# Cross-engine ordering around PSUM bank 7 in the attention layer's target-score matmuls

A Trainium2 kernel in raw Bass, reviewed for correctness before it was run.

## The reference

~~~python
import numpy as np
import jax
import jax.numpy as jnp
def _softmax(x, axis=-1):
    return jax.nn.softmax(x, axis=axis)
def _gelu(x):
    return jax.nn.gelu(x, approximate=True)
def _silu(x):
    return jax.nn.silu(x)
def _sigmoid(x):
    return jax.nn.sigmoid(x)
def _layernorm(x, axis=-1, eps=1e-05):
    m = jnp.mean(x, axis=axis, keepdims=True)
    v = jnp.var(x, axis=axis, keepdims=True)
    return (x - m) / jnp.sqrt(v + eps)
def _scatter_add(tgt, idx, src, axis=0):
    return tgt.at[idx].add(src)
def _segment_sum(src, seg, n):
    return jax.ops.segment_sum(src, seg, n)
kernel_name = 'mk_adj_preln_d2_adj_r2_c76716'
def setup_inputs(seed: int=0):
    np.random.seed(seed)
    _w = jnp.asarray
    def _rec_inputs():
        import jax
        import jax.numpy as jnp
        _gk = jax.random.key(seed)
        x = -0.000929 + 1 * jax.random.normal(jax.random.fold_in(_gk, 1), (4096, 128), jnp.float32)
        _a = jax.random.bernoulli(jax.random.fold_in(_gk, 2), 0.00195312, (4096, 4096))
        _a = jnp.logical_or(_a, jnp.swapaxes(_a, -1, -2))
        _a = jnp.logical_or(_a, jnp.eye(4096, dtype=bool))
        adj = _a.astype(jnp.int32)
        return (x, adj)
    x, adj = _rec_inputs()
    def _L0_gnn_setup():
        import jax, jax.numpy as jnp
        import numpy as np
        from jax import lax
        N = 4096
        D = 128
        CHUNK = 128
        key = jax.random.key(seed)
        k1, k2 = jax.random.split(key)
        x = jax.random.normal(k1, (N, D), dtype=jnp.float32)
        adj = jax.random.randint(k2, (N, N), 0, 2, dtype=jnp.int32)
        return {'x': x, 'adj': adj}
    _L0_gnn_all = _L0_gnn_setup()
    _L0_gnn_in = {k: v for k, v in _L0_gnn_all.items() if k in ()}
    del _L0_gnn_all
    def _L1_gnn_setup():
        import jax, jax.numpy as jnp
        import numpy as np
        N = 4096
        D_IN = 128
        D_OUT = 128
        ALPHA = 0.2
        NEG = -9000000000000000.0
        key = jax.random.key(seed)
        k1, k2, k3, k4 = jax.random.split(key, 4)
        input = jax.random.normal(k1, (N, D_IN), dtype=jnp.float32)
        adj = jax.random.randint(k2, (N, N), 0, 2, dtype=jnp.int32)
        lim_w = 1.414 * np.sqrt(6.0 / (D_IN + D_OUT))
        W = jax.random.uniform(k3, (D_IN, D_OUT), jnp.float32, -lim_w, lim_w)
        lim_a = 1.414 * np.sqrt(6.0 / (2 * D_OUT + 1))
        a = jax.random.uniform(k4, (2 * D_OUT, 1), jnp.float32, -lim_a, lim_a)
        return {'input': input, 'adj': adj, 'W': W, 'a': a}
    _L1_gnn_all = _L1_gnn_setup()
    _L1_gnn_in = {k: v for k, v in _L1_gnn_all.items() if k in ('W', 'a')}
    del _L1_gnn_all
    return {'x': x, 'adj': adj, 'L1_gnn_W': _L1_gnn_in['W'], 'L1_gnn_a': _L1_gnn_in['a']}
def reference(x, adj, L1_gnn_W, L1_gnn_a):
    import jax
    import jax.numpy as jnp
    def _L0_gnn_ref(x, adj):
        import jax, jax.numpy as jnp
        import numpy as np
        from jax import lax
        N = 4096
        D = 128
        CHUNK = 128
        n, d = x.shape
        neg = jnp.finfo(x.dtype).min
        adj_chunks = adj.reshape(n // CHUNK, CHUNK, n)
        def step(carry, a):
            mask = a != 0
            masked = jnp.where(mask[:, :, None], x[None, :, :], neg)
            m = jnp.max(masked, axis=1)
            has_nbr = jnp.any(mask, axis=1)
            out = jnp.where(has_nbr[:, None], m, jnp.zeros((), x.dtype))
            return (carry, out)
        _, out = lax.scan(step, None, adj_chunks)
        return out.reshape(n, d)
    def _L1_gnn_ref(input, adj, W, a):
        import jax, jax.numpy as jnp
        import numpy as np
        N = 4096
        D_IN = 128
        D_OUT = 128
        ALPHA = 0.2
        NEG = -9000000000000000.0
        h = input @ W
        a1 = a[:D_OUT, 0]
        a2 = a[D_OUT:, 0]
        e = (h @ a1)[:, None] + (h @ a2)[None, :]
        e = jnp.where(e > 0, e, ALPHA * e)
        e = jnp.where(adj > 0, e, NEG)
        attention = jax.nn.softmax(e, axis=1)
        h_prime = attention @ h
        return jax.nn.elu(h_prime)
    h = jnp.maximum(_layernorm(x, axis=-1), 0.0)
    x = x + _L0_gnn_ref(h, adj)
    h = jnp.maximum(_layernorm(x, axis=-1), 0.0)
    x = x + _L1_gnn_ref(h, adj, L1_gnn_W, L1_gnn_a)
    return x
_drawn_inputs = setup_inputs
def setup_inputs(seed=0):
    import zlib
    import numpy as np
    out = dict(_drawn_inputs(seed))
    spreads = {}
    factors = {}
    for name, (base, spread) in spreads.items():
        noise = np.random.default_rng([zlib.crc32(name.encode()), seed]).standard_normal(out[name].shape)
        drawn = base * np.exp(spread * noise) if base else spread * noise
        out[name] = jnp.asarray(drawn.astype(out[name].dtype))
    for name, factor in factors.items():
        out[name] = (out[name] * factor).astype(out[name].dtype)
    return out
~~~

## The kernel before

This version failed with a data race:

~~~text
PsumBankConflict: PSUM bank conflict (core 0): PE WRITE(bank7) and the earlier DVE READ(bank7) both use PSUM bank 7, partitions 0-31, and nothing orders them: the earlier instruction is DVE instruction #906 and engine PE is only synchronized with DVE instructions through #904. Two engines may not access one 2048-byte PSUM bank within the same 32-partition quadrant at the same time, reads included and whether or not their bytes overlap (here partitions 0-127 on DVE and 0-127 on PE): the bank is one single-ported RAM per partition and the hardware does not arbitrate. On trn2 the NEFF runs to completion and NRT reports TRAINIUM_NC_ERROR_TYPE_PSUM_COLLISION (NRT_EXEC_COMPLETED_WITH_ERR, code 1004), a colliding read can return corrupted data and a colliding Activation or DVE write is mostly dropped; measured for every pairing of a PE write, an Activation read or write and a DVE read or write in one block, clean across quadrants and across banks. Order the two with a semaphore wait, or put them on different banks. (neuron-cc's scheduler fences such pairs, in a pass concourse does not run; Tile serializes the accesses to each PSUM bank.)
[cut]
~~~

Parts that the change does not touch are left out, as marked.

~~~python
import math
import concourse.bass as bass
from concourse import mybir
from contextlib import ExitStack
F32, F16, I32, U16 = mybir.dt.float32, mybir.dt.float16, mybir.dt.int32, mybir.dt.uint16
ALU, ACT, AX = mybir.AluOpType, mybir.ActivationFunctionType, mybir.AxisListType
P = 128
N = 4096
D = 128
C = N // P
TI = 512
TILES = N // TI
ROWS = TI // P
PAIR = 2
STEPS = C // PAIR
UNIT = 4
UNITS = STEPS // UNIT
UCOLS = UNIT * PAIR * P
W = PAIR * TI
MARK = 1024.0
HSCALE = 4096.0
QUAD = 4
SUBSETS = 1 << QUAD
GROUPS = C // QUAD
WORDS = GROUPS * P
SLOTS = 8
NG = 3
LATE = 4
MID = 64.5
EPS = 1e-5
FAR = 2.0 ** 93
ALPHA = 0.2
TINY = 1e-18
STEEP_LOG = 32.0
STEEP = math.exp(STEEP_LOG)
def gnn_two_layers(nc, x, adj, w, a, out):
    ctx = ExitStack()
    with ctx:
        def sb(name, shape, dt, at=None):
            return (at or ctx).enter_context(nc.sbuf_tensor(name, shape, dt))
# ... lines 41 to 45 left out
        edge_units = nc.dram_tensor("edge_units", (TILES * UNITS * P, UNIT * W), F16).ap()
        subset_max = nc.dram_tensor("subset_max", (SUBSETS * WORDS, D), F32).ap()
        w_in, x1_in = ctx.enter_context(nc.semaphore("w_in")), ctx.enter_context(nc.semaphore("x1_in"))
# ... lines 49 to 68 left out
def prepare(nc, x_rows, w, a, w_sb, a12, w_in, hs, h_hi, h_lo, ident_h, ident32, order_w, bit_w, word):
    ctx = ExitStack()
    with ctx:
        xs = ctx.enter_context(nc.sbuf_tensor("xs", [P, C, D], F32))
        diff_i = ctx.enter_context(nc.sbuf_tensor("diff_i", [P, P], I32))
        diff = ctx.enter_context(nc.sbuf_tensor("diff", [P, P], F32))
        word_i = ctx.enter_context(nc.sbuf_tensor("word_i", [P, GROUPS, P], I32))
        stats = ctx.enter_context(nc.sbuf_tensor("ln1_stats", [P, C, 6], F32))
        mom = ctx.enter_context(nc.sbuf_tensor("ln1_mom", [P, C, 2], F32))
        std = ctx.enter_context(nc.sbuf_tensor("ln1_std", [P, C], F32))
        rstd = ctx.enter_context(nc.sbuf_tensor("ln1_rstd", [P, C], F32))
        eps = ctx.enter_context(nc.sbuf_tensor("ln1_eps", [P, 1], F32))
        sem = lambda name: ctx.enter_context(nc.semaphore(name))
# ... lines 82 to 84 left out
        G = C // 4
# ... lines 86 to 144 left out
def neighbour_max(nc, adj, x_rows, edge_units, subset_max, hs, x1_in, h_hi, h_lo, ident_h, ident32, order_w, bit_w, word,
                  best, left, entry, found):
    ctx = ExitStack()
    with ctx:
        sb = lambda name, shape, dt: ctx.enter_context(nc.sbuf_tensor(name, shape, dt))
        ps = lambda name, shape, dt: ctx.enter_context(nc.psum_tensor(name, shape, dt))
        sem = lambda name: ctx.enter_context(nc.semaphore(name))
        ALL = TILES * STEPS
        LAG = 10
        RESTS = 6
        KEEP = 2
        KEPT = 3
        STAGES = 4
        LOADS = ALL // KEEP
        AHEAD = 4
        KCOLS = KEEP * PAIR * P
# ... lines 161 to 194 left out
        CHAINS = ((3, 1, 2), (7, 3, 4), (15, 7, 8), (11, 3, 8), (5, 1, 4), (13, 5, 8), (6, 2, 4), (14, 6, 8), (9, 1, 8), (10, 2, 8), (12, 4, 8))
        SINGLES = {1: 0, 2: 1, 4: 2, 8: 3}
# ... lines 197 to 201 left out
        with nc.Block() as block:
# ... lines 203 to 382 left out
            def _(dve):
                V = nc.vector
# ... lines 385 to 431 left out
                V.memset(neg[:, :], 1.0 - MARK)
                V.memset(mid[:, :], MARK - MID)
                V.memset(ones[:, :], 1.0)
                V.memset(ones_h[:, :], 1.0).then_inc(consts_made, 1)
                split(0)
                for g in range(ALL):
                    q, p = g // STEPS, g % STEPS
                    if g + 1 < ALL:
                        split(g + 1)
                    for k in range(2):
                        take(g, k)
                    if g < len(CHAINS):
                        join(g)
                    if p == 0 and q >= 1:
                        fold(q - 1)
                    n, i = (g - STEPS - 2) // QUAD, (g - STEPS - 2) % QUAD
                    if n >= 0 and i == 0:
                        search(n)
                    if n >= 0 and i == 1:
                        name(n)
                    n, i = (g - STEPS - 2 - LAG) // QUAD, (g - STEPS - 2 - LAG) % QUAD
                    if n >= 0 and i < 3:
                        halve(n, i)
                fold(TILES - 1)
                for n in range((ALL - 1 - STEPS - 2) // QUAD + 1, C):
                    search(n)
                    name(n)
                dve.wait_ge(entry_ready, C)
                V.tensor_reduce(over[:, 0:1], tops[:, :, SLOTS - 1], AX.X, ALU.max).then_inc(topped, 1)
                dve.wait_ge(topped, C + 1)
                V.tensor_scalar(over[:, 1:2], over[:, 0:1], float(WORDS), None, ALU.is_ge).then_inc(over_ready, 1)
                for n in range((ALL - 1 - STEPS - 2 - LAG) // QUAD + 1, C - LATE):
                    for i in range(3):
                        halve(n, i)
                dve.wait_ge(summed, 1)
                V.tensor_scalar(flag[:, :], key_ps[0:1, 0:1], 0.5, None, ALU.is_gt).then_inc(flag_ready, 1)
                dve.wait_ge(flag_ready, 1)
                redo = dve.value_load(flag[0:1, 0:1], min_val=0, max_val=1)
                with dve.If(redo > 0):
                    dve.wait_ge(folded, 2 * TILES)
                    with dve.Fori(0, TILES) as q:
                        V.memset(acc[:, 0, 0, :], 0.0).then_inc(again_max, 1)
                        with dve.Fori(0, C) as c:
                            V.sem_inc(again_go, 1)
                            wait_apart(dve, again_in, (q * C + c + 1) * 16, passed_dve)
                            with dve.Fori(0, P // 2) as e:
                                for k in range(2):
                                    last = V.tensor_scalar(first[:, 0, k * TI:(k + 1) * TI], edge_t[:, 0, 0:TI], ident32[:, bass.ds(e * 2 + k, 1)], None,
                                                           ALU.mult)
                                last.then_inc(again_sel, 1)
                                wait_apart(dve, again_pick, (q * C + c) * (P // 2) + e + 1, passed_dve)
                                wait_apart(dve, again_max, q * (C * (P // 2) + 3) + c * (P // 2) + e + 1, passed_dve)
                                V.tensor_tensor(acc[:, 0, 0, :], pick_ps[0][:, :], acc[:, 0, 0, :], ALU.max).then_inc(again_max, 1)
                        wait_apart(dve, again_max, q * (C * (P // 2) + 3) + C * (P // 2) + 1, passed_dve)
                        V.tensor_tensor(acc[:, 0, 0, 0:TI], acc[:, 0, 0, 0:TI], acc[:, 0, 0, TI:W], ALU.max).then_inc(again_max, 1)
                        wait_apart(dve, again_max, q * (C * (P // 2) + 3) + C * (P // 2) + 2, passed_dve)
                        V.tensor_tensor(best[:, bass.ds(q * TI, TI)], best[:, bass.ds(q * TI, TI)], acc[:, 0, 0, 0:TI], ALU.max).then_inc(again_max, 1)
                        wait_apart(dve, again_max, (q + 1) * (C * (P // 2) + 3), passed_dve)
                dve.end_ifs()
def finish(nc, adj, edge_units, subset_max, out_rows, w_sb, a12, w_in, ident32, best, left, entry, found, x1, x1_in):
    ctx = ExitStack()
    with ctx:
        sb = lambda name, shape, dt: ctx.enter_context(nc.sbuf_tensor(name, shape, dt))
        ps = lambda name, shape, dt: ctx.enter_context(nc.psum_tensor(name, shape, dt))
        sem = lambda name: ctx.enter_context(nc.semaphore(name))
        GR = C // ROWS
        LAST = GR - 1
        PARTS = ((0, 4), (4, LAST), (LAST, GR))
        EDGES = 4
        WEIGHTS = 6
        ALL = TILES * C
        PER = UNIT * PAIR
        h = sb("h1", [P, C, D], F32)
        h_t = sb("h1_t", [P, N], F32)
        wh = sb("wh", [P, C, D + 1], F32)
        edges = sb("edges", [P, EDGES, UNIT * W], F16)
        weight = sb("weight", [P, WEIGHTS, TI], F32)
        limit = sb("limit", [P, 2, TI], F32)
        slope = sb("slope", [P, C], F32)
        gain = sb("gain", [P, C], F32)
        w_t = sb("w_t", [P, D], F32)
        a_wide = sb("a_wide", [P, 2 * D], F32)
        wa = sb("wa", [P, 2 * D], F32)
        tops = sb("target_tops", [P, 4], F32)
        shifts = sb("target_shifts", [P, 2], F32)
        stats, mom = sb("ln2_stats", [P, C, 6], F32), sb("ln2_mom", [P, C, 2], F32)
        var, rstd, shift = sb("ln2_var", [P, C], F32), sb("ln2_rstd", [P, C], F32), sb("ln2_shift", [P, C], F32)
        square, std, eps = sb("ln2_square", [P, C], F32), sb("ln2_std", [P, C], F32), sb("ln2_eps", [P, 1], F32)
        den = sb("den", [P, C], F32)
        rden = sb("rden", [P, C], F32)
        att = sb("att", [P, 2, ROWS, D], F32)
        low = sb("low", [P, 2, ROWS, D], F32)
        ones = sb("ones1", [P, P], F32)
        least = sb("least", [P, 3], F32)
        flag = sb("flag1", [1, 1], I32)
        source = sb("source", [P, C], F32)
        top = sb("top", [P, 2], F32)
        banks = [ps(f"bank{i}", [P, 512], F32) for i in range(8)]
        out_ps = lambda q, b: banks[q % 2 * ROWS + b]
        small_ps = banks[7]
        wt_ps, wa_ps, t_ps, turn_ps, spread_ps = (small_ps[:, 0:D], small_ps[:, D:3 * D], small_ps[:, 3 * D:3 * D + C], small_ps[0:1, 0:P],
                                                  small_ps[:, 3 * D + C:3 * D + C + 1])
        RING = ["col0", "col1", "col2", "col3", "col4", "col5", "col6", "wh0", "wh1", "wh2", "wh3", "wh4", "wh5", "wh6", "row7", "col7", "wh7", "source1"]
        ring = lambda name: banks[4 + RING.index(name) % 3]
        gathered = [sem(f"late_gathered{i}") for i in range(NG)]
        halved, reduced = sem("late_halved"), sem("late_reduced")
        rows_put, joined, x1_made, wide_made = sem("rows_put"), sem("joined"), sem("x1_made"), sem("wide_made")
        small_put, small_took = sem("small_put"), sem("small_took")
        mom_made, std_made, scaled, step = sem("mom_made"), sem("std_made"), sem("ln2_scaled"), sem("ln2_step")
        h_made, col_put, col_took = sem("h_made"), sem("col_put"), sem("col_took")
        t_put, t_top, t_turned, t_all, t_spread, shifted = (sem("target_" + e) for e in ("put", "top", "turned", "all", "spread", "shifted"))
        curves = sem("curves_made")
        source_put, limited, capped = sem("source_put"), sem("limited"), sem("capped")
        wh_put, wh_made, wh_last = sem("wh_put"), sem("wh_made"), sem("wh_last")
        edge_in = [sem(f"edge_in{i}") for i in range(EDGES)]
        made, mixed, den_made, rden_made, normed = sem("made"), sem("mixed"), sem("den_made"), sem("rden_made"), sem("normed")
        low_made, low_exp, kept_made, summed_up, finished = sem("low_made"), sem("low_exp"), sem("kept_made"), sem("summed_up"), sem("finished")
        stored = [sem(f"stored{i}") for i in range(2)]
        last_low, last_sum, last_done, last_stored = (sem("last_" + e) for e in ("low", "sum", "done", "stored"))
        least_made, summed, flag_made = sem("least_made"), sem("summed"), sem("flag_made")
        redo_put, redo_took, redo_wh, redo_go, redo_in, redo_step, redo_shift, redo_exp, redo_turn, redo_move, redo_mix, redo_low, redo_lexp, redo_done, redo_out = (
            sem("redo_" + e) for e in ("put", "took", "wh", "go", "in", "step", "shift", "exp", "turn", "move", "mix", "low", "lexp", "done", "out"))
        passed_sp, passed_pe, passed_act, passed_dve = (sem("passed_" + e) for e in ("sp", "pe", "act", "dve"))
        group = lambda t, g: t[:, g * 512:(g + 1) * 512]
        score = edges[:, 0:2, :].rearrange("p u n -> p (u n)").bitcast(F32)
        rows_i = edges[:, 2:4, :].rearrange("p u n -> p (u n)").bitcast(I32)
        rows_f = edges[:, 2:4, :].rearrange("p u n -> p (u n)").bitcast(F32)
        target = h[:, :, :].rearrange("p c d -> p (c d)")
        with nc.Block() as block:
            @block.sync
            def _(sp):
                for m in range(TILES * UNITS):
                    if m >= EDGES:
                        sp.wait_ge(made, (m - EDGES + 1) * PER)
                    sp.dma_start(edges[:, m % EDGES, :], edge_units[m * P:(m + 1) * P, :]).then_inc(edge_in[m % EDGES], 16)
                q = TILES - 1
                sp.wait_ge(last_done, 1)
                sp.dma_start(out_rows[:, q * ROWS:(q + 1) * ROWS, :], low[:, q % 2, :, :]).then_inc(last_stored, 16)
                sp.wait_ge(last_stored, 16)
                sp.wait_ge(stored[0], 16 * (TILES // 2))
                sp.wait_ge(stored[1], 16 * (TILES // 2 - 1))
                sp.wait_ge(flag_made, 1)
                redo = sp.value_load(flag[0:1, 0:1], min_val=0, max_val=1)
                with sp.If(redo > 0):
                    with sp.Fori(0, C) as r:
                        wait_apart(sp, redo_go, r + 1, passed_sp)
                        sp.dma_start(rows_i, adj[bass.ds(r * P, P), :]).then_inc(redo_in, 16)
                        wait_apart(sp, redo_done, r + 1, passed_sp)
                        sp.dma_start(out_rows[:, bass.ds(r, 1), :], low[:, 0, 0:1, :]).then_inc(redo_out, 16)
                    sp.wait_ge(redo_out, 16 * C)
                sp.end_ifs()
            @block.gpsimd
            def _(pool):
                def cut(q):
                    if q >= 2:
                        pool.wait_ge(stored[q % 2], 16 * (q // 2))
                    pool.wait_ge(normed, (q + 1) * ROWS)
                    al, ll = att[:, q % 2, :, :], low[:, q % 2, :, :]
                    nc.gpsimd.tensor_scalar(ll, al, 0.0, None, ALU.min).then_inc(low_made, 1)
                    nc.gpsimd.tensor_scalar(al, al, 0.0, -1.0, ALU.max, ALU.add).then_inc(kept_made, 1)
                    pool.wait_ge(kept_made, q + 1)
                    nc.gpsimd.tensor_tensor(al, al, x1[:, q * ROWS:(q + 1) * ROWS, :], ALU.add).then_inc(summed_up, 1)
                    pool.wait_ge(summed_up, q + 1)
                    pool.wait_ge(low_exp, q + 1)
                    nc.gpsimd.tensor_tensor(ll, ll, al, ALU.add).then_inc(finished, 1)
                    pool.wait_ge(finished, q + 1)
                    nc.gpsimd.dma_start(out_rows[:, q * ROWS:(q + 1) * ROWS, :], ll).then_inc(stored[q % 2], 16)
                for n in range(C - LATE, C):
                    at = n - (C - LATE)
                    if at >= NG:
                        pool.wait_ge(reduced, at - NG + 1)
                    for s in range(SLOTS):
                        nc.gpsimd.indirect_dma_start(found[:, n % NG, s, :], None, subset_max,
                                                     bass.IndirectOffsetOnAxis(entry[:, n, s:s + 1], 0)).then_inc(gathered[at % NG], 16)
                for q in range(TILES - 1):
                    cut(q)
            @block.tensor
            def _(pe):
                def rows(g):
                    if g == LAST:
                        pe.wait_ge(wh_made, RING_WH["row7"])
                    elif g >= 4:
                        pe.wait_ge(joined, g - 3)
                    to = ring("row7") if g == LAST else banks[g % 4]
                    for c in range(ROWS):
                        last = nc.tensor.transpose(to[:, c * P:(c + 1) * P], best[:, (g * ROWS + c) * P:(g * ROWS + c + 1) * P], ident32[:, :])
                    last.then_inc(rows_put, 1)
                def columns(g):
                    if g == LAST:
                        pe.wait_ge(wh_made, RING_WH["col7"])
                    elif g == 3:
                        pe.wait_ge(col_took, 1)
                    elif g >= 4:
                        pe.wait_ge(col_took, g - 2)
                    pe.wait_ge(h_made, (g + 1) * ROWS)
                    for c in range(ROWS):
                        last = nc.tensor.transpose(ring(f"col{g}")[:, c * P:(c + 1) * P], h[:, g * ROWS + c, :], ident32[:, :])
                    last.then_inc(col_put, 1)
                def targets(g):
                    pe.wait_ge(col_took, g + 1)
                    for c in range(g * ROWS, (g + 1) * ROWS):
                        last = nc.tensor.matmul(t_ps[:, c:c + 1], h_t[:, c * P:(c + 1) * P], wa[:, 0:1], start=True, stop=True)
                    last.then_inc(t_put, 1)
                def sources(q):
                    if q == 0:
                        pe.wait_ge(joined, 4)
                        to = banks[3]
                    elif q == 1:
                        pe.wait_ge(joined, GR)
                        to = ring("source1")
                    else:
                        pe.wait_ge(normed, (q - 1) * ROWS)
                        to = out_ps(q, ROWS - 1)
                    nc.tensor.matmul(to[:, :], wa[:, D:2 * D], group(h_t, q), start=True, stop=True).then_inc(source_put, 1)
                def project(g):
                    if g == 0:
                        pe.wait_ge(col_took, 5)
                    elif g == 1:
                        pe.wait_ge(col_took, 6)
                    elif g == 2:
                        pe.wait_ge(col_took, 7)
                    elif g == LAST:
                        pe.wait_ge(col_took, LAST + 1)
                        pe.wait_ge(wh_made, RING_WH["wh7"])
                    else:
                        pe.wait_ge(wh_made, (g - 2) * ROWS)
                    for c in range(g * ROWS, (g + 1) * ROWS):
                        last = nc.tensor.matmul(ring(f"wh{g}")[:, c % ROWS * D:(c % ROWS + 1) * D], h_t[:, c * P:(c + 1) * P], w_sb[:, :], start=True, stop=True)
                    last.then_inc(wh_put, 1)
                def mix(n):
                    q, c = n // C, n % C
                    pe.wait_ge(made, n + 1)
                    if q == 0:
                        pe.wait_ge(wh_made, c + 1)
                        if c % ROWS == 0:
                            pe.wait_ge(wh_last, 2 if c == LAST * ROWS else 1)
                    if c == 0:
                        if q == 0:
                            pe.wait_ge(joined, LAST)
                        elif q == 1:
                            pe.wait_ge(wh_made, C)
                            pe.wait_ge(curves, 2)
                            pe.wait_ge(t_all, 2)
                        else:
                            pe.wait_ge(normed, (q - 1) * ROWS)
                        pe.wait_ge(limited, q + 1)
                    for b in range(ROWS):
                        last = nc.tensor.matmul(out_ps(q, b)[:, 0:D + 1], weight[:, n % WEIGHTS, b * P:(b + 1) * P], wh[:, c, :],
                                                start=c == 0, stop=c == C - 1)
                    last.then_inc(mixed, 1)
                RING_WH = {"row7": 5 * ROWS, "col7": 6 * ROWS, "wh7": 7 * ROWS}
                for g in range(4):
                    rows(g)
                pe.wait_ge(w_in, 48)
                nc.tensor.transpose(wt_ps, w_sb[:, :], ident32[:, :]).then_inc(small_put, 1)
                pe.wait_ge(small_took, 1)
                pe.wait_ge(wide_made, 2)
                nc.tensor.matmul(wa_ps, w_t[:, :], a_wide[:, :], start=True, stop=True).then_inc(small_put, 1)
                for g in range(4, LAST):
                    rows(g)
                pe.wait_ge(small_took, 2)
                for g in range(4):
                    columns(g)
                    targets(g)
                pe.wait_ge(t_top, 1)
                nc.tensor.transpose(turn_ps, tops[:, 0:1], ident32[:, :]).then_inc(t_turned, 1)
                sources(0)
                pe.wait_ge(t_all, 1)
                nc.tensor.matmul(spread_ps, ones[0:1, :], tops[0:1, 1:2], start=True, stop=True).then_inc(t_spread, 1)
                for g in range(4, LAST):
                    columns(g)
                    targets(g)
                for g in range(4):
                    project(g)
                for n in range(ALL):
                    mix(n)
                    q, c = n // C, n % C
                    if q == 0:
                        if c in (3, 7, 11):
                            project(4 + c // 4)
                        if c == 13:
                            rows(LAST)
                        if c == LAST * ROWS - 2:
                            columns(LAST)
                            targets(LAST)
                        if c == LAST * ROWS - 1:
                            project(LAST)
                            sources(1)
                    elif c == 8 and q + 1 < TILES:
                        sources(q + 1)
                pe.wait_ge(least_made, 2)
                pe.wait_ge(normed, C - ROWS)
                nc.tensor.matmul(banks[0][:, 0:1], ones[:, :], least[:, 1:2], start=True, stop=True).then_inc(summed, 1)
                pe.wait_ge(flag_made, 1)
                pe.wait_ge(normed, C)
                redo = pe.value_load(flag[0:1, 0:1], min_val=0, max_val=1)
                with pe.If(redo > 0):
                    for g in range(8):
                        nc.tensor.matmul(banks[g][:, :], wa[:, 0:D], h_t[:, g * TI:(g + 1) * TI], start=True, stop=True).then_inc(redo_put, 1)
                    pe.wait_ge(redo_took, 1)
                    for c in range(C):
                        last = nc.tensor.matmul(banks[0][:, c:c + 1], h_t[:, c * P:(c + 1) * P], wa[:, D:D + 1], start=True, stop=True)
                    last.then_inc(redo_put, 1)
                    pe.wait_ge(redo_took, 9)
                    for g in range(GR):
                        for c in range(g * ROWS, (g + 1) * ROWS):
                            last = nc.tensor.matmul(banks[g][:, (c % ROWS) * D:(c % ROWS + 1) * D], h_t[:, c * P:(c + 1) * P], w_sb[:, :], start=True, stop=True)
                        last.then_inc(redo_put, 1)
                    pe.wait_ge(redo_wh, GR)
                    pe.wait_ge(redo_took, 10)
                    with pe.Fori(0, C) as r:
                        wait_apart(pe, redo_exp, r + 1, passed_pe)
                        for g in range(GR):
                            for c in range(ROWS):
                                last = nc.tensor.transpose(banks[0][:, c * P:(c + 1) * P], score[:, (g * ROWS + c) * P:(g * ROWS + c + 1) * P], ident32[:, :])
                            last.then_inc(redo_turn, 1)
                            wait_apart(pe, redo_move, r * GR + g + 1, passed_pe)
                            for c in range(ROWS):
                                last = nc.tensor.matmul(banks[1][:, 0:D + 1], weight[:, 0, c * P:(c + 1) * P], wh[:, g * ROWS + c, :],
                                                        start=g == 0 and c == 0, stop=g == GR - 1 and c == ROWS - 1)
                            last.then_inc(redo_mix, 1)
                pe.end_ifs()
            @block.scalar
            def _(act):
                def move(g):
                    act.wait_ge(col_put, g + 1)
                    nc.scalar.activation(group(h_t, g), ring(f"col{g}")[:, :], ACT.Copy).then_inc(col_took, 1)
                def normalise(i):
                    lo, hi = PARTS[i]
                    act.wait_ge(mom_made, i + 1)
                    nc.scalar.activation(std[:, lo * ROWS:hi * ROWS], mom[:, lo * ROWS:hi * ROWS, 1], ACT.Sqrt, bias=eps[:, :]).then_inc(std_made, 1)
                    act.wait_ge(scaled, i + 1)
                    for g in range(lo, hi):
                        for c in range(g * ROWS, (g + 1) * ROWS):
                            nc.scalar.activation(h[:, c, :], x1[:, c, :], ACT.Relu, scale=rstd[:, c:c + 1], bias=shift[:, c:c + 1]).then_inc(h_made, 1)
                        if g > lo:
                            move(g - 1)
                    move(hi - 1)
                def curve(lo, hi):
                    act.wait_ge(t_put, hi)
                    nc.scalar.activation(slope[:, lo * ROWS:hi * ROWS], t_ps[:, lo * ROWS:hi * ROWS], ACT.Exp, scale=1.0 - ALPHA, bias=shifts[:, 0:1])
                    nc.scalar.activation(gain[:, lo * ROWS:hi * ROWS], t_ps[:, lo * ROWS:hi * ROWS], ACT.Exp, scale=ALPHA, bias=shifts[:, 1:2]).then_inc(curves, 1)
                def bound(q):
                    if q >= 2:
                        act.wait_ge(made, (q - 1) * C)
                    act.wait_ge(source_put, q + 1)
                    of = banks[3] if q == 0 else ring("source1") if q == 1 else out_ps(q, ROWS - 1)
                    nc.scalar.activation(limit[:, q % 2, :], of[:, :], ACT.Exp, scale=ALPHA - 1.0, bias=shifts[:, 0:1]).then_inc(limited, 1)
                def gather_wh(g):
                    act.wait_ge(wh_put, g + 1)
                    for c in range(g * ROWS, (g + 1) * ROWS):
                        nc.scalar.activation(wh[:, c, 0:D], ring(f"wh{g}")[:, c % ROWS * D:(c % ROWS + 1) * D], ACT.Copy, scale=gain[:, c:c + 1]).then_inc(wh_made, 1)
                def norm(q):
                    act.wait_ge(rden_made, q + 1)
                    if q >= 2:
                        act.wait_ge(finished, q - 1)
                    for b in range(ROWS):
                        r = q * ROWS + b
                        nc.scalar.activation(att[:, q % 2, b, :], out_ps(q, b)[:, 0:D], ACT.Copy, scale=rden[:, r:r + 1]).then_inc(normed, 1)
                    if q == TILES - 1:
                        act.wait_ge(last_low, 1)
                    else:
                        act.wait_ge(low_made, q + 1)
                    nc.scalar.activation(low[:, q % 2, :, :], low[:, q % 2, :, :], ACT.Exp).then_inc(low_exp, 1)
                act.wait_ge(small_put, 1)
                nc.scalar.activation(w_t[:, :], wt_ps, ACT.Copy).then_inc(small_took, 1)
                act.wait_ge(small_put, 2)
                nc.scalar.activation(wa[:, :], wa_ps, ACT.Copy).then_inc(small_took, 1)
                normalise(0)
                normalise(1)
                act.wait_ge(shifted, 2)
                bound(0)
                curve(0, LAST)
                act.wait_ge(curves, 1)
                for g in range(LAST):
                    gather_wh(g)
                normalise(2)
                curve(LAST, GR)
                act.wait_ge(curves, 2)
                gather_wh(LAST)
                bound(1)
                for q in range(TILES):
                    if 2 <= q + 1 < TILES:
                        bound(q + 1)
                    norm(q)
                act.wait_ge(flag_made, 1)
                act.wait_ge(last_done, 1)
                redo = act.value_load(flag[0:1, 0:1], min_val=0, max_val=1)
                with act.If(redo > 0):
                    for g in range(GR):
                        act.wait_ge(redo_put, 10 + g)
                        nc.scalar.activation(wh[:, g * ROWS:(g + 1) * ROWS, 0:D], banks[g][:, :].rearrange("p (c d) -> p c d", d=D), ACT.Copy).then_inc(redo_wh, 1)
                    with act.Fori(0, C) as r:
                        wait_apart(act, redo_shift, r + 1, passed_act)
                        nc.scalar.activation(score, score, ACT.Exp, bias=top[:, 1:2]).then_inc(redo_exp, 1)
                        wait_apart(act, redo_low, r + 1, passed_act)
                        nc.scalar.activation(low[:, 0, 0, :], low[:, 0, 0, :], ACT.Exp).then_inc(redo_lexp, 1)
                act.end_ifs()
            @block.vector
            def _(dve):
                V = nc.vector
# ... lines 833 to 848 left out
                def join(g):
                    dve.wait_ge(rows_put, g + 1)
                    of = ring("row7") if g == LAST else banks[g % 4]
                    lg = left[:, g * ROWS:(g + 1) * ROWS, :].rearrange("p c d -> p (c d)")
                    V.tensor_tensor(lg, of[:, :], lg, ALU.max).then_inc(joined, 1)
# ... lines 854 to 921 left out
                dve.wait_ge(t_spread, 1)
                V.tensor_scalar(shifts[:, 1:2], spread_ps, -ALPHA, None, ALU.mult).then_inc(shifted, 1)
                V.tensor_scalar(shifts[:, 0:1], spread_ps, ALPHA - 1.0, None, ALU.mult).then_inc(shifted, 1)
                cap(0)
                dve.wait_ge(curves, 1)
                V.tensor_copy(wh[:, 0:LAST * ROWS, D], gain[:, 0:LAST * ROWS]).then_inc(wh_last, 1)
                for n in range(ALL):
                    q, c = n // C, n % C
                    if q == 0:
# ... lines 931 to 938 left out
                        if c == 16:
                            scales(2)
                        if c == LAST * ROWS:
                            dve.wait_ge(t_put, GR)
                            V.tensor_reduce(tops[:, 2:3], t_ps, AX.X, ALU.max).then_inc(t_all, 1)
                            dve.wait_ge(curves, 2)
                            V.tensor_copy(wh[:, LAST * ROWS:C, D], gain[:, LAST * ROWS:C]).then_inc(wh_last, 1)
                    if c == 0 and q >= 1:
                        cap(q)
# ... lines 948 to 977 left out
                with dve.If(redo > 0):
# ... lines 979 to 985 left out
                    STEPS_R = 8
# ... lines 987 to 1015 left out
def kernel(x, adj, L1_gnn_W, L1_gnn_a):
# ... lines 1017 to 1021 left out
    for name, arr in (("x", x), ("adj", adj), ("w", L1_gnn_W), ("a", L1_gnn_a)):
        arr = np.ascontiguousarray(arr)
        arrays[name] = arr
        args.append(nc.dram_tensor(name, arr.shape, mybir.dt.from_np(arr.dtype), kind="ExternalInput").ap())
    out = nc.dram_tensor("out", (N, D), F32, kind="ExternalOutput").ap()
# ... lines 1027 to 1030 left out
~~~

## The change

The second layer packs its small PSUM results (`wt_ps`, `wa_ps`, `t_ps`, `turn_ps`, `spread_ps`) into bank 7, where TensorE writes and ScalarE and VectorE read. The change makes `targets(4)` wait until VectorE has taken both shifts from `spread_ps`. It also makes `targets(LAST)` wait until ScalarE has finished the first `curve` over `t_ps`. TensorE should then never write bank 7 while another engine is still reading it.

~~~diff
--- before.py
+++ after.py
@@ -628,8 +628,12 @@
                         last = nc.tensor.transpose(ring(f"col{g}")[:, c * P:(c + 1) * P], h[:, g * ROWS + c, :], ident32[:, :])
                     last.then_inc(col_put, 1)
                 def targets(g):
                     pe.wait_ge(col_took, g + 1)
+                    if g == 4:
+                        pe.wait_ge(shifted, 2)
+                    elif g == LAST:
+                        pe.wait_ge(curves, 1)
                     for c in range(g * ROWS, (g + 1) * ROWS):
                         last = nc.tensor.matmul(t_ps[:, c:c + 1], h_t[:, c * P:(c + 1) * P], wa[:, 0:1], start=True, stop=True)
                     last.then_inc(t_put, 1)
                 def sources(q):
~~~

## The check

The check is the build for the chip, then a run in the instruction-level simulator with its race detector on. The run must end, and the outputs must be finite and agree with the reference within bounds. The ways it can end:

A. it passes
B. a data race: two accesses to the same memory (SBUF, PSUM or DRAM) that nothing orders, a PSUM bank conflict among them
C. a semaphore race: a wait that different increments can meet, or an increment or clear that is not ordered with a wait and can change what the wait sees
D. deadlock or hang: instructions wait on each other for ever, whether the build finds the cycle, the simulator stops, or the run times out
E. NaN or inf turns up in an output or on the way
F. wrong values: finite, but they differ from the reference by more than the check allows
G. a read of memory that was never written or still holds another tile's data, or an access out of bounds
H. the build refuses the kernel: no space, an operand or instruction that the hardware rules do not allow, or a check of the builder such as low-precision accumulation
I. the chip stops the program with an error

## The review, before the run

**The reported conflict.** TensorE writes `spread_ps` after `t_all` 1 and then runs `columns(4)` and `targets(4)`. VectorE reads `spread_ps` twice, and each read increments `shifted`. Before the change, `targets(4)` waited only for `col_took` 5, which says nothing about those reads. The message fits this: TensorE was synchronized only to just before them. `pe.wait_ge(shifted, 2)` now covers both reads.

**Does the new wait deadlock?** `shifted` needs `t_spread`, which TensorE issues before `columns(4)`. When TensorE reaches `targets(4)`, ScalarE is in `normalise(1)` and has done `move(4)`; it will block in `move(5)` on `col_put` 6. That cannot hold up VectorE: `scaled` 2 is already given, because `h_made` 20 and `col_took` 5 depend on it. Some VectorE lines before `dve.wait_ge(t_spread, 1)` are hidden, but the old failure shows that VectorE reached the reads.

**`curves` 1 at `targets(LAST)`.** ScalarE runs `curve(0, LAST)` before `normalise(2)`, and `move(LAST)` gives `col_took` 8. The wait is therefore already implied, and harmless.

**Other TensorE writes to bank 7.**
- `wa_ps` waits for `small_took` 1, and `targets(0)` follows `small_took` 2.
- `turn_ps` waits for `t_top` 1, and `spread_ps` waits for `t_all` 1.
- `mix` at q = 1, c = 0 writes banks 4 to 7 after `wh_made` 32, `curves` 2, `t_all` 2 and `limited` 2.
- `start=True` clears written-bits across the bank, but no accumulation group is open there in this phase, and `t_ps` data stays.

**Ring banks 4, 5 and 6.**
- `wh0`, `wh1`, `wh2` reuse the banks of `col4`, `col5`, `col6` after `col_took` 5, 6, 7.
- `row7` (bank 6) waits for `wh_made` 20, `col7` (bank 4) for 24 and `wh7` (bank 5) for 28.
- `source1` (bank 6) waits for `joined` 8. All are safe.

**Banks 0 to 3.** `rows(g)` waits for `joined` g-3. The first `mix` waits for `joined` 7 and `limited` 1. Later `sources` and `mix` wait for `normed`. All are safe.

**ScalarE against VectorE on bank 7.** This is the least trusted place. The quoted checker rule counts reads, and the Trainium skill's page "PSUM — Partial Sum Buffer" says that a ScalarE read paired with a VectorE read of one bank and quadrant collides as well.

The early phase is ordered. ScalarE waits for `shifted` 2 before `curve(0, LAST)`, and VectorE waits for `curves` 1 before its main loop.

The last group is not ordered:
- ScalarE, in `curve(LAST, GR)`, does `act.wait_ge(t_put, hi)` with hi = 8. It then reads `t_ps[:, 28:32]` twice, and only the second read increments `curves` to 2.
- VectorE, at c = 28, does `dve.wait_ge(t_put, GR)` and then `V.tensor_reduce(tops[:, 2:3], t_ps, AX.X, ALU.max)`. Only after that does it do `dve.wait_ge(curves, 2)`.

Both wait for the same TensorE increment, given by `targets(7)` after `mix(26)`. They may then read bank 7, partitions 0-127, together. ScalarE's preceding waits (`mom_made` 3, `scaled` 3, `col_put` 8, `t_put` 8) do not include the reduce, whose `t_all` 2 is awaited in the printed lines only by TensorE. VectorE's visible waits give it `curves` 1 but not 2 at the reduce. Hidden lines 931 to 938 lie at or before this point, and nothing visible makes them wait for `curves` 2.

The old run stopped at `targets(4)`, before this pair. The new waits fence only TensorE and leave the two readers unordered. Moving `dve.wait_ge(curves, 2)` ahead of the reduce would order them.

**Numerics, shapes, space.** The change adds only waits, so values, layouts and allocations stay the same. The new waits read monotonic counters (`shifted` ends at 2, `curves` at 2), each incremented by one engine.

Chances: A 13%, B 78%, C 2%, D 3%, E 1%, F 1%, G 1%, H 1%, I 0%.

Forecast: B.

## The result

The version failed with a data race.

~~~text
PsumBankConflict: PSUM bank conflict (core 0): Activation READ(bank7) and the earlier DVE READ(bank7) both use PSUM bank 7, partitions 0-31, and nothing orders them: the earlier instruction is DVE instruction #960 and engine Activation is only synchronized with DVE instructions through #958. Two engines may not access one 2048-byte PSUM bank within the same 32-partition quadrant at the same time, reads included and whether or not their bytes overlap (here partitions 0-127 on DVE and 0-127 on Activation): the bank is one single-ported RAM per partition and the hardware does not arbitrate. On trn2 the NEFF runs to completion and NRT reports TRAINIUM_NC_ERROR_TYPE_PSUM_COLLISION (NRT_EXEC_COMPLETED_WITH_ERR, code 1004), a colliding read can return corrupted data and a colliding Activation or DVE write is mostly dropped; measured for every pairing of a PE write, an Activation read or write and a DVE read or write in one block, clean across quadrants and across banks. Order the two with a semaphore wait, or put them on different banks. (neuron-cc's scheduler fences such pairs, in a pass concourse does not run; Tile serializes the accesses to each PSUM bank.)
Prior Instruction I-11330 : DVE TensorReduce wait:S[target_put]>=8 out=[dt.float32@target_tops_set+2:[[4, 128], [1, 1]]] in=[dt.float32@bank7_set+384:[[512, 128], [1, 32]]] op=AluOpType.max axis=AxisListType.X  update:S[target_all]++1
Current Instruction I-10941 : ACT Activation wait:S[target_put]>=8 out=[dt.float32@slope_set+28:[[32, 128], [1, 4]]] in=[dt.float32@bank7_set+412:[[512, 128], [1, 4]], dt.float32@target_shifts_set:[[2, 128], [1, 1]], 0.8, 0] func=ActivationFunctionType.Exp 
~~~

## The repair

A later version passed the same check. Against the failing version:

~~~diff
--- before.py
+++ after.py
@@ -937,22 +937,22 @@
                                 halve(C - 2, i)
                         if c == 14:
                             for i in range(3):
                                 halve(C - 1, i)
                             dve.wait_ge(reduced, LATE)
                             moments(*PARTS[2])
                         if c == 16:
                             scales(2)
                         if c == LAST * ROWS:
+                            dve.wait_ge(curves, 2)
+                            V.tensor_copy(wh[:, LAST * ROWS:C, D], gain[:, LAST * ROWS:C]).then_inc(wh_last, 1)
                             dve.wait_ge(t_put, GR)
                             V.tensor_reduce(tops[:, 2:3], t_ps, AX.X, ALU.max).then_inc(t_all, 1)
-                            dve.wait_ge(curves, 2)
-                            V.tensor_copy(wh[:, LAST * ROWS:C, D], gain[:, LAST * ROWS:C]).then_inc(wh_last, 1)
                     if c == 0 and q >= 1:
                         cap(q)
                     weigh(n)
                     done = (n - WEIGHTS + 1) // C - 1
                     if (n - WEIGHTS + 1) % C == 0 and done >= 0:
                         invert(done)
                 invert(TILES - 1)
                 q = TILES - 1
                 al, ll = att[:, q % 2, :, :], low[:, q % 2, :, :]
~~~

## Why

**The fault.** Two engines read bank 7 after waiting for the same TensorE increment, and neither waits for the other.

- ScalarE runs `curve(LAST, GR)`. With `GR` = 32 // 4 = 8 and `LAST` = 7, `act.wait_ge(t_put, hi)` waits for `t_put` 8. Two `Exp` activations then read `t_ps[:, 28:32]`, the first into `slope` and the second into `gain`. Only the second increments `curves`, to 2.
- VectorE, in the q = 0 trip with `c == LAST * ROWS`, which is c = 28, did `dve.wait_ge(t_put, GR)`. It then ran `V.tensor_reduce(tops[:, 2:3], t_ps, AX.X, ALU.max)` over all 32 columns. Its `dve.wait_ge(curves, 2)` came only after the reduce.

The eighth `t_put` comes from the last matmul of `targets(LAST)` and releases both readers. In the other direction, the reduce gives `t_all` 2. The only printed wait for that value is TensorE's, before `mix` at q = 1, c = 0. ScalarE's own wait before the read is for `t_put`. Nothing printed therefore orders the reduce against those two activations.

**How the message follows.** `t_ps` starts at column 3 * D = 384 of `small_ps = banks[7]`. The prior instruction reads `bank7_set+384` with count 32, which is the reduce. The current one reads `bank7_set+412`, and 384 + 28 = 412, with count 4 and scale 0.8 = 1 - `ALPHA`. That is the `slope` activation of the last group. Both print `wait:S[target_put]>=8`. The checker recorded the reduce as DVE #960, while ScalarE was synchronized only through #958.

**What the change under review did.** Its two waits are both in TensorE's `targets`. The earlier report, a TensorE write against DVE read #906, did not return, and this run stopped at a later DVE instruction. That agrees with `pe.wait_ge(shifted, 2)` ordering the two `spread_ps` reads before `targets(4)`. A TensorE wait cannot order a ScalarE read against a VectorE read that are both released by TensorE's next increment.

**What the repair does.** `dve.wait_ge(curves, 2)` now stands before the reduce. `curves` 2 is given by the second activation of the last `curve`, and ScalarE issues the `slope` read before it. So both ScalarE reads of that group precede the VectorE read. This is a real order between the two readers, not a silenced check, and the later version passed.

The moved `V.tensor_copy(wh[:, LAST * ROWS:C, D], gain[:, LAST * ROWS:C])` does not touch PSUM. It needs `curves` 2 for `gain` and only travels with its wait. Moving the wait alone should be enough, not run. `dve.wait_ge(t_put, GR)` is now implied by `curves` 2, because ScalarE waited for `t_put` 8 first.

**What stays open.** No run shows whether `pe.wait_ge(curves, 1)` at `targets(LAST)` was needed. By the code it is implied by `col_took` 8, since ScalarE runs `move(LAST)` after `curve(0, LAST)`.

## On a chip

Harm is possible. The Trainium skill's page "PSUM — Partial Sum Buffer" reports a ScalarE read with a VectorE read of one bank and quadrant raising `PSUM_COLLISION` (status 1004) in every measured execute, with colliding readers mostly getting wrong data, which here would be the last group's `slope` or `gain`, or the maximum in `tops`. Those measurements used streams of 16 back-to-back accesses, so how often these short reads (4 and 32 columns), released by one increment, would really overlap is not shown.

## The review in hindsight

The review was right in letter, pair and bank. The deciding step was to treat two reads as a conflict and then compare what each reader waits for: "Both wait for the same TensorE increment, given by `targets(7)` after `mix(26)`." It checked both directions, noting that `t_all` 2 is awaited in the printed lines only by TensorE and that VectorE had `curves` 1 but not 2 at the reduce. It also saw that the new waits "fence only TensorE". The tool's two printed instructions are exactly that reduce and the first activation of `curve(LAST, GR)`, and the repair moves `dve.wait_ge(curves, 2)` as the review proposed. Its caution about the omitted lines cost nothing: the part of them printed with the repair shows no wait for `curves` 2. No real flaw shows in the parts the run tests.

## What to carry to other kernels

When a bank-conflict report is fixed for one pair of engines, list every access to that bank on all engines and check each pair, reads against reads included. Two consumers that wait for the same producer increment are ordered after the producer but not, by that wait, with each other; look for a chain of waits from one's completion to the other's start, and where there is none, add a wait or use different banks. If such a wait already stands just after the second access, try moving it ahead, and check that the awaited engine needs nothing that the waiting engine does after that point; here the wait was moved together with the copy that followed it, and that version passed.
